# A change to a kernel

A Trainium2 kernel in raw Bass for eight cores. Each change is traced through the code before it is run; then its result is given, and at the end why.

## The inputs

From the reference program:

~~~python
kernel_name = 'mk_prb_d1_jaxref_1024_7dd415'
def setup_inputs(seed: int = 0):
    np.random.seed(seed)
    _w = jnp.asarray
    def _L0_attn_setup():
        import jax, jax.numpy as jnp
        from jax import lax
        import numpy as np
        import math
        EMBED_DIM = 1024
        NUM_HEADS = 16
        REDUCTION = 2
        key = jax.random.key(seed)
        ks = jax.random.split(key, 11)
        B, N, C = (2, 4096, EMBED_DIM)
        s = 1.0 / math.sqrt(C)
        return {'x': jax.random.normal(ks[0], (B, N, C), jnp.float32), 'q_w': jax.random.normal(ks[1], (C, C), jnp.float32) * s, 'q_b': jax.random.normal(ks[2], (C,), jnp.float32) * s, 'k_w': jax.random.normal(ks[3], (C, C), jnp.float32) * s, 'k_b': jax.random.normal(ks[4], (C,), jnp.float32) * s, 'v_w': jax.random.normal(ks[5], (C, C), jnp.float32) * s, 'v_b': jax.random.normal(ks[6], (C,), jnp.float32) * s, 'conv_w': jax.random.normal(ks[7], (C, 1, 3), jnp.float32) * 0.5, 'conv_b': jax.random.normal(ks[8], (C,), jnp.float32) * 0.1, 'out_w': jax.random.normal(ks[9], (C, C), jnp.float32) * s, 'out_b': jax.random.normal(ks[10], (C,), jnp.float32) * s}
    _L0_attn_in = _L0_attn_setup()
    def _L0_ffn_setup():
        import jax, jax.numpy as jnp
        import numpy as np
        EPS = 1e-08
        def _ternary_linear(x, w):
            alpha = jnp.mean(jnp.abs(w))
            w_t = jnp.sign(w) * (jnp.abs(w) > 0.5 * alpha).astype(w.dtype)
            w_q = w + jax.lax.stop_gradient(w_t - w)
            d = x.shape[-1]
            rms = jnp.sqrt(jnp.sum(x * x, axis=-1, keepdims=True)) / jnp.sqrt(jnp.asarray(d, x.dtype))
            x_norm = x / (rms + EPS)
            return jnp.einsum('bsd,fd->bsf', x_norm, w_q)
        key = jax.random.key(seed)
        k1, k2, k3 = jax.random.split(key, 3)
        d_model, d_ff = (1024, 4096)
        B, S = (4, 4096)
        x = jax.random.normal(k1, (B, S, d_model), dtype=jnp.float32)
        w_up = jax.random.normal(k2, (d_ff, d_model), dtype=jnp.float32) * 0.02
        w_down = jax.random.normal(k3, (d_model, d_ff), dtype=jnp.float32) * 0.02
        return {'x': x, 'w_up': w_up, 'w_down': w_down}
    _L0_ffn_in = _L0_ffn_setup()
    _d = {
        "L0_attn_x": _L0_attn_in["x"],
        "L0_attn_q_w": _L0_attn_in["q_w"],
        "L0_attn_q_b": _L0_attn_in["q_b"],
        "L0_attn_k_w": _L0_attn_in["k_w"],
        "L0_attn_k_b": _L0_attn_in["k_b"],
        "L0_attn_v_w": _L0_attn_in["v_w"],
        "L0_attn_v_b": _L0_attn_in["v_b"],
        "L0_attn_conv_w": _L0_attn_in["conv_w"],
        "L0_attn_conv_b": _L0_attn_in["conv_b"],
        "L0_attn_out_w": _L0_attn_in["out_w"],
        "L0_attn_out_b": _L0_attn_in["out_b"],
        "L0_ffn_w_up": _L0_ffn_in["w_up"],
        "L0_ffn_w_down": _L0_ffn_in["w_down"],
    }
    _x0 = _d["L0_attn_x"]
    _d["L0_attn_x"] = jax.random.normal(jax.random.fold_in(jax.random.key(seed), 1), (2, 8192, 1024), dtype=_x0.dtype)
    del _x0
    return _d
~~~

## The kernel

This version passes the check below. Parts that the changes do not touch are left out, as marked.

~~~python
import numpy as np
import ml_dtypes
from contextlib import ExitStack
import concourse.bass as bass
import concourse.mybir as mybir
from concourse.bass_utils import run_bass_kernel_spmd
F32 = mybir.dt.float32
BF16 = mybir.dt.bfloat16
AF = mybir.ActivationFunctionType
ALU = mybir.AluOpType
AX = mybir.AxisListType
S, NQ, D, H, F = 8192, 2048, 1024, 16, 4096
CKV, QTS = 512, 512
G = D // 128
FG = F // 128
KV = S // 2
KVG = KV // 128
NCH = KV // CKV
NQT = NQ // QTS
QSUB = QTS // 128
DH = D // H
SCALE = 1.0 / float(np.sqrt(DH))
NB = 4
NJC = S // (128 * NB)
NJO = NQ // (128 * NB)
NLN = NJC + NJO
CS = 2 * CKV
CW = CS + 128
NJ = CKV // 128
VROW = H * 65
WA = 2048
WT = 1024
NALPHA = 32
NTERN = 64
NBLK = G * NQT
def w_tile(w, width, it):
    rows, cols = w.shape
    if cols >= width:
        r, c = divmod(it, cols // width)
        return (w[r * 128:(r + 1) * 128, c * width:(c + 1) * width],
                [[width, 128], [1, width]])
    rpt = 128 * (width // cols)
    return (w[it * rpt:(it + 1) * rpt, :].rearrange("(a p) c -> p a c", p=128),
            [[width, 128], [cols, rpt // 128], [1, cols]])
def wait_all(eng, pairs):
    for s, v in pairs:
        eng.wait_ge(s, v)
def alpha_after(i):
    return range(min(NALPHA, 2 * i), min(NALPHA, 2 * (i + 1)))
def build_nc():
    nc = bass.Bass("TRN2", target_bir_lowering=False)
    def din(name, shape):
        return nc.dram_tensor(name, shape, F32, kind="ExternalInput")
# ... lines 54 to 62 left out
    y = nc.dram_tensor("y", [NQ, D], F32, kind="ExternalOutput")
    ident_in = nc.dram_tensor("ident", [128, 128], BF16, kind="ExternalInput")
    xn_fm_sc = nc.dram_tensor("xn_fm_sc", [D, S], BF16)
    xn_own_fm_sc = nc.dram_tensor("xn_own_fm_sc", [D, NQ], BF16)
    r1_sc = nc.dram_tensor("r1_sc", [NQ, 1], F32)
    wq_bf = nc.dram_tensor("wq_bf", [D, D], BF16)
    wk_bf = nc.dram_tensor("wk_bf", [D, D], BF16)
    wv_bf = nc.dram_tensor("wv_bf", [D, D], BF16)
    wo_bf = nc.dram_tensor("wo_bf", [D, D], BF16)
    kt_sc = nc.dram_tensor("kt_sc", [D, KV], BF16)
    vp_sc = nc.dram_tensor("vp_sc", [KV, VROW], BF16)
    wup_t_sc = nc.dram_tensor("wup_t_sc", [F, D], BF16)
    wdn_t_sc = nc.dram_tensor("wdn_t_sc", [D, F], BF16)
    wupT_sc = nc.dram_tensor("wupT_sc", [D, F], BF16)
    wdnT_sc = nc.dram_tensor("wdnT_sc", [F, D], BF16)
    es = ExitStack()
    def sb(name, shape, dt, scope=es):
        return scope.enter_context(nc.sbuf_tensor(name, shape, dt))
    def sem(name):
        return es.enter_context(nc.semaphore(name))
    def sems(name, n):
        return [sem(f"{name}{i}") for i in range(n)]
    qb_sb = sb("qb_sb", [128, G], F32)
    kb_sb = sb("kb_sb", [128, G], F32)
    vb_sb = sb("vb_sb", [128, G], F32)
    cb_sb = sb("cb_sb", [128, G], F32)
    cw_sb = sb("cw_sb", [128, 3 * G], F32)
    ones_bf = sb("ones_bf", [128, 1], BF16)
    ones_row_f = sb("ones_row_f", [1, 128], F32)
    ones_row_b = sb("ones_row_b", [1, 128], BF16)
    ob_row = sb("ob_row", [1, D], F32)
    obc = sb("obc", [128, D], F32)
    den = sb("den", [1, 1024], F32)
    rec = sb("rec", [1, 1024], F32)
    recb = sb("recb", [1, 1024], BF16)
# ... lines 98 to 107 left out
    absb = [sb(f"absb{i}", [128, WA], BF16, scope_w) for i in range(3)]
# ... lines 109 to 117 left out
    scope_kv = ExitStack()
    kwT = sb("kwT", [128, G * D], BF16, scope_kv)
    vwT = sb("vwT", [128, G * D], BF16, scope_kv)
    xnc = [sb(f"xnc{i}", [128, G * CW], BF16, scope_kv) for i in range(2)]
    xdT = [sb(f"xdT{i}", [128, G * CKV], BF16, scope_kv) for i in range(2)]
    cacc = [sb(f"cacc{i}", [128, CKV], F32, scope_kv) for i in range(2)]
    ktb = [sb(f"ktb{i}", [128, CKV], BF16, scope_kv) for i in range(2)]
    vpb = [sb(f"vpb{i}", [128, VROW], BF16, scope_kv) for i in range(2)]
    scope_kv.close()
    scope_w.close()
    attnT = sb("attnT", [128, G * NQ], BF16)
    scope_q = ExitStack()
    qTall = sb("qTall", [128, G * NQ], BF16, scope_q)
    scope_qp = ExitStack()
    qwT = sb("qwT", [128, G * D], BF16, scope_qp)
    xnT = sb("xnT", [128, G * QTS], BF16, scope_qp)
    scope_qp.close()
    scope_at = ExitStack()
    tmpn = sb("tmpn", [64, 1024], F32, scope_at)
    PTW = [sb(f"PTW{i}", [128, 1024], BF16, scope_at) for i in range(2)]
    rawb = sb("rawb", [65, 1024], F32, scope_at)
    bcsb = sb("bcsb", [64, 1024], F32, scope_at)
    ktg = [sb(f"ktg{i}", [128, KV], BF16, scope_at) for i in range(2)]
    vg = [sb(f"vg{i}", [128, KVG * 130], BF16, scope_at) for i in range(2)]
    twb = [sb(f"twb{i}", [128, WT], F32, scope_at) for i in range(2)]
    tb = [sb(f"tb{i}", [128, WT], BF16, scope_at) for i in range(2)]
    tbf = [sb(f"tbf{i}", [128, WT], BF16, scope_at) for i in range(2)]
    rtb = [sb(f"rtb{i}", [128, WT], BF16, scope_at) for i in range(2)]
    scope_at.close()
    scope_q.close()
# ... lines 148 to 151 left out
    h2s = [sb(f"h2s{i}", [128, QTS], BF16) for i in range(4)]
# ... lines 153 to 155 left out
    pW3 = es.enter_context(nc.psum_tensor("pw3", [128, 1024], F32))
    pG, pH = pW3[:, 0:512], pW3[:, 512:1024]
    pAL = [pG, pH]
    scope_t = ExitStack()
    pT = [scope_t.enter_context(nc.psum_tensor(f"pt{i}", [128, 1024], BF16))
          for i in range(2)]
    scope_t.close()
    pW = [es.enter_context(nc.psum_tensor(f"pw{i}", [128, 1024], F32))
          for i in range(3)] + [pW3]
    ps = [pW[i // 2][:, (i % 2) * 512:(i % 2) * 512 + 512] for i in range(8)]
    pE, pF = ps[4], ps[5]
    d_cast, d_small = sem("d_cast"), sem("d_small")
    v_const, p_obc, v_obc = sem("v_const"), sem("p_obc"), sem("v_obc")
    d_x, d_wa = sems("d_x", 3), sems("d_wa", 2)
    v_stat, v_aggr, a_ln, a_rs, v_nmr = (sem(n) for n in ("v_stat", "v_aggr", "a_ln", "a_rs", "v_nmr"))
    a_sq, v_r1, d_r1 = sem("a_sq"), sem("v_r1"), sem("d_r1")
    a_norm, p_tp, v_fm = sem("a_norm"), sem("p_tp"), sem("v_fm")
    d_fm = sems("d_fm", 2)
    a_abs, p_al, v_al = sem("a_abs"), sem("p_al"), sem("v_al")
    d_kvw, v_zp, v_conv = sem("d_kvw"), sem("v_zp"), sem("v_conv")
    d_xnc, d_kt, d_vp = sems("d_xnc", 2), sems("d_kt", 2), sems("d_vp", 2)
    p_k, v_k, p_v, v_v = sem("p_k"), sem("v_k"), sem("p_v"), sem("v_v")
    v_half, p_thr, v_thr = sem("v_half"), sem("p_thr"), sem("v_thr")
    d_qw, p_q, a_q = sem("d_qw"), sem("p_q"), sem("a_q")
    d_xq = sems("d_xq", 2)
    d_kv = sems("d_kv", 2)
    p_qk, a_e, p_av = sem("p_qk"), sem("a_e"), sem("p_av")
    v_raw, v_den, p_bc, v_bc, v_rcp, v_num, v_att = (
        sem(n) for n in ("v_raw", "v_den", "p_bc", "v_bc", "v_rcp", "v_num", "v_att"))
    d_tl, d_ts, d_rl, d_rs = sems("d_tl", 2), sems("d_ts", 2), sems("d_rl", 2), sems("d_rs", 2)
    v_cmp, v_tern = sem("v_cmp"), sem("v_tern")
    d_fw, d_r1r, p_b1, v_b1 = sem("d_fw"), sem("d_r1r"), sem("p_b1"), sem("v_b1")
    d_xf = sems("d_xf", 2)
    v_xn, p_up, a_g, v_h2, p_h2 = (sem(n) for n in ("v_xn", "p_up", "a_g", "v_h2", "p_h2"))
    a_l2, a_e2, v_s2, v_q2, v_rb, p_b2, v_b2 = (
        sem(n) for n in ("a_l2", "a_e2", "v_s2", "v_q2", "v_rb", "p_b2", "v_b2"))
    d_wd, d_res, d_y = sems("d_wd", 2), sems("d_res", 2), sems("d_y", 2)
    g_hs, p_dn, v_ob, v_y = sem("g_hs"), sem("p_dn"), sem("v_ob"), sem("v_y")
    SMALL = (4 * G + G + 2) * 16
    def n_slot(n, slot, of=2):
        return (n - slot + of - 1) // of
    ln_end = [(a_norm, NLN), (p_tp, NLN * NB), (v_fm, NLN * NB), (a_abs, NALPHA), (p_al, NALPHA),
              (v_al, 2), (d_fm[0], 16 * NLN // 2), (d_fm[1], 16 * NLN // 2), (d_r1, 16 * NJO)]
    kv_end = [(v_conv, 3 * G * NCH), (p_v, 8 * NCH), (v_v, 8 * NCH), (v_k, 8 * NCH),
              (d_kt[0], 16 * 4 * NCH), (d_kt[1], 16 * 4 * NCH),
              (d_vp[0], 16 * 2 * NCH), (d_vp[1], 16 * 2 * NCH), (v_thr, 6)]
    q_end = [(p_q, 8 * NQT), (a_q, 8 * NQT)]
    at_end = [(p_av, NBLK * KVG), (v_att, 2 * NBLK), (p_bc, NBLK),
              (d_rs[0], 16 * 32), (d_rs[1], 16 * 32)]
    def ln_src(i):
        return (x_ctx, xn_fm_sc, i * NB * 128) if i < NJC else (x_own, xn_own_fm_sc, (i - NJC) * NB * 128)
    w_pair = (w_up, w_down)
    def sp_program(e):
        for vec, t in ((q_b, qb_sb), (k_b, kb_sb), (v_b, vb_sb), (conv_b, cb_sb)):
# ... lines 210 to 216 left out
        for i in range(NLN):
# ... lines 218 to 223 left out
            for j in alpha_after(i):
                if j >= 2:
                    e.wait_ge(a_abs, j - 1)
                src_w, ap = w_tile(w_pair[j // 16], WA, j % 16)
                e.dma_start(out=bass.AP(wbuf[j % 2], 0, ap), in_=src_w).then_inc(d_wa[j % 2], 16)
        wait_all(e, ln_end)
        e.wait_ge(d_cast, 64)
        for wsc, t in ((wk_bf, kwT), (wv_bf, vwT)):
            for g in range(G):
                e.dma_start(out=t[:, g * D:(g + 1) * D], in_=wsc[0:D, g * 128:(g + 1) * 128],
                            transpose=True).then_inc(d_kvw, 16)
        for c in range(NCH):
            if c == 0:
                e.wait_ge(v_zp, 1)
                e.dma_start(out=bass.AP(xnc[0], 128, [[G * CW, 128], [CW, G], [1, CS]]),
                            in_=xn_fm_sc[0:D, 0:CS].rearrange("(g p) c -> p g c", p=128)
# ... lines 240 to 248 left out
        for g in range(G):
            e.dma_start(out=qwT[:, g * D:(g + 1) * D], in_=wq_bf[0:D, g * 128:(g + 1) * 128],
                        transpose=True).then_inc(d_qw, 16)
        for qt in range(NQT):
            if qt >= 1:
# ... lines 254 to 257 left out
        wait_all(e, q_end)
        for g in range(G):
            if g >= 2:
                e.wait_ge(p_av, (g - 1) * NQT * KVG)
            e.dma_start(out=ktg[g % 2][:, :], in_=kt_sc[g * 128:(g + 1) * 128, :]).then_inc(d_kv[g % 2], 16)
            e.dma_start(out=vg[g % 2][:, :],
                        in_=bass.AP(vp_sc, 2 * g * 65, [[VROW, 128], [128 * VROW, KVG], [1, 130]])
                        ).then_inc(d_kv[g % 2], 16)
            for qt in range(NQT):
                for j in range((g * NQT + qt) * 4, (g * NQT + qt) * 4 + 4):
                    b = j % 2
                    if j < NTERN:
                        if j >= 2:
                            e.wait_ge(d_ts[b], 16 * (j // 2))
                        src_w, ap = w_tile(w_pair[j // 32], WT, j % 32)
                        e.dma_start(out=bass.AP(twb[b], 0, ap), in_=src_w).then_inc(d_tl[b], 16)
                    else:
                        r = j - NTERN
# ... lines 276 to 281 left out
                        else:
                            src_t = wdn_t_sc[0:WT, (r - 32) * 128:(r - 31) * 128]
                        e.dma_start(out=rtb[b][:, :], in_=src_t, transpose=True).then_inc(d_rl[b], 16)
        wait_all(e, at_end)
        for g in range(G):
            e.dma_start(out=wupT[:, g * F:(g + 1) * F],
                        in_=wupT_sc[g * 128:(g + 1) * 128, 0:F]).then_inc(d_fw, 16)
            e.dma_start(out=owT[:, g * D:(g + 1) * D], in_=wo_bf[0:D, g * 128:(g + 1) * 128],
                        transpose=True).then_inc(d_fw, 16)
        for qt in range(NQT):
            q0 = qt * QTS
# ... lines 293 to 350 left out
        for qt in range(NQT):
# ... lines 352 to 361 left out
    def act_program(s):
        s.wait_ge(v_const, 1)
        for i in range(NLN):
            b = i % 3
            s.wait_ge(v_aggr, NB * (i + 1))
            s.activation(lnt[b][:, 0:NB], mv[b][:, 1:2 * NB:2], AF.Ln,
                         bias=epsln[:, 0:1], scale=1.0).then_inc(a_ln, 1)
            s.wait_ge(a_ln, i + 1)
            s.activation(lnt[b][:, NB:2 * NB], lnt[b][:, 0:NB], AF.Exp,
                         bias=0.0, scale=-0.5).then_inc(a_rs, 1)
            if i >= NJC:
                if i >= NJC + 3:
                    s.wait_ge(d_r1, 16 * (i - NJC - 2))
                s.activation(sqt[b][:, 0:NB], mv[b][:, 1:2 * NB:2], AF.Sqrt).then_inc(a_sq, 1)
            for sub in range(NB):
# ... lines 377 to 380 left out
                ins = s.activation(nbuf[b][:, sub * D:(sub + 1) * D], xbuf[b][:, sub * D:(sub + 1) * D],
                                   AF.Identity, bias=lnt[b][:, 2 * NB + sub:2 * NB + sub + 1],
                                   scale=lnt[b][:, NB + sub:NB + sub + 1])
            ins.then_inc(a_norm, 1)
            for j in alpha_after(i):
                s.wait_ge(d_wa[j % 2], 16 * (j // 2 + 1))
                if j >= 3:
                    s.wait_ge(p_al, j - 2)
                s.activation(absb[j % 3][:, :], wbuf[j % 2][:, :], AF.Abs).then_inc(a_abs, 1)
        wait_all(s, kv_end)
        for n in range(NQT * G):
            qt, og = divmod(n, G)
            s.wait_ge(p_q, n + 1)
            s.activation(qTall[:, og * NQ + qt * QTS:og * NQ + (qt + 1) * QTS], ps[og % 4][:, 0:QTS],
                         AF.Identity, bias=qb_sb[:, og:og + 1], scale=1.0).then_inc(a_q, 1)
        wait_all(s, q_end)
        for n in range(NBLK * KVG):
            s.wait_ge(p_qk, n + 1)
            if n >= 2:
                s.wait_ge(p_av, n - 1)
            s.activation(PTW[n % 2][:, :], pW[n % 2][:, :], AF.Exp, bias=0.0, scale=SCALE).then_inc(a_e, 1)
        wait_all(s, at_end)
        for qt in range(NQT):
            for fc in range(FG):
                n = qt * FG + fc
                s.wait_ge(p_up, n + 1)
                if qt >= 1 and fc == 0:
# ... lines 408 to 410 left out
            s.wait_ge(p_h2, FG * (qt + 1))
            s.activation(den[0:1, 0:QTS], pG[0:1, 0:QTS], AF.Ln, bias=0.0, scale=1.0).then_inc(a_l2, 1)
            s.wait_ge(a_l2, qt + 1)
            s.activation(den[0:1, 512:512 + QTS], den[0:1, 0:QTS], AF.Exp,
                         bias=0.0, scale=0.5).then_inc(a_e2, 1)
    def dve_program(v):
        v.memset(ones_bf[:, :], 1.0)
        v.memset(ones_row_f[:, :], 1.0)
        v.memset(ones_row_b[:, :], 1.0)
        v.memset(epsln[:, :], 1e-5).then_inc(v_const, 1)
        v.wait_ge(p_obc, 1)
        v.tensor_copy(obc[:, 0:512], pG[:, 0:512])
        v.wait_ge(p_obc, 2)
        v.tensor_copy(obc[:, 512:1024], pH[:, 0:512]).then_inc(v_obc, 1)
        def alpha_sum(j):
            if j % 16 == 15:
                wi = j // 16
                v.wait_ge(p_al, j + 1)
                v.reduce_sum(asum_p[wi][0:1, 0:1], pAL[wi][0:1, 0:512], axis=AX.X).then_inc(v_al, 1)
        for i in range(NLN):
            b = i % 3
# ... lines 432 to 443 left out
            v.scalar_tensor_tensor(lnt[b][:, 2 * NB:3 * NB], mv[b][:, 0:2 * NB:2], -1.0,
                                   lnt[b][:, NB:2 * NB], ALU.mult, ALU.mult).then_inc(v_nmr, 1)
            if i >= NJC:
                o = i - NJC
# ... lines 448 to 450 left out
                v.tensor_scalar(sqt[b][:, NB:2 * NB], sqt[b][:, NB:2 * NB], 1e-8, None,
                                ALU.add).then_inc(v_r1, 1)
                v.wait_ge(v_r1, 3 * o + 2)
                v.reciprocal(sqt[b][:, 2 * NB:3 * NB], sqt[b][:, NB:2 * NB]).then_inc(v_r1, 1)
            for sub in range(NB):
                n = i * NB + sub
# ... lines 457 to 461 left out
            for j in alpha_after(i):
                if j >= 2:
                    alpha_sum(j - 2)
        alpha_sum(NALPHA - 2)
        alpha_sum(NALPHA - 1)
        wait_all(v, ln_end)
        v.memset(bass.AP(xnc[0], 0, [[G * CW, 128], [CW, G], [1, 128]]), 0.0)
        v.memset(bass.AP(vpb[0], 64, [[VROW, 128], [65, H], [1, 1]]), 1.0)
        v.memset(bass.AP(vpb[1], 64, [[VROW, 128], [65, H], [1, 1]]), 1.0).then_inc(v_zp, 1)
        def conv(c):
            b = c % 2
            v.wait_ge(d_small, SMALL)
            v.wait_ge(d_xnc[b], 16 * (c // 2 + 1))
            if c >= 2:
                v.wait_ge(p_v, 8 * (c - 1))
            if c == 0:
                v.wait_ge(v_zp, 1)
            for g in range(G):
                n = 3 * (c * G + g)
                def tap(off):
                    return bass.AP(xnc[b], g * CW + off, [[G * CW, 128], [2, CKV]])
                if n >= 1:
                    v.wait_ge(v_conv, n)
                v.tensor_scalar(cacc[b][:, :], tap(127), cw_sb[:, g * 3:g * 3 + 1],
                                cb_sb[:, g:g + 1], ALU.mult, ALU.add).then_inc(v_conv, 1)
                v.wait_ge(v_conv, n + 1)
                v.scalar_tensor_tensor(cacc[1 - b][:, :], tap(128), cw_sb[:, g * 3 + 1:g * 3 + 2],
                                       cacc[b][:, :], ALU.mult, ALU.add).then_inc(v_conv, 1)
                v.wait_ge(v_conv, n + 2)
                v.scalar_tensor_tensor(xdT[b][:, g * CKV:(g + 1) * CKV], tap(129),
                                       cw_sb[:, g * 3 + 2:g * 3 + 3], cacc[1 - b][:, :],
                                       ALU.mult, ALU.add).then_inc(v_conv, 1)
        def kv_out(c):
            for og in range(G):
# ... lines 496 to 499 left out
                v.tensor_scalar(ktb[og % 2][:, :], ps[og][:, 0:CKV], kb_sb[:, og:og + 1],
                                None, ALU.add).then_inc(v_k, 1)
            for jg in range(NJ):
                for half in range(2):
                    kvg = c * NJ + jg
                    v.wait_ge(p_v, c * 8 + jg * 2 + half + 1)
                    if half == 0 and kvg >= 2:
                        v.wait_ge(d_vp[kvg % 2], 16 * (kvg // 2))
                    pb = ps[jg * 2 + half]
                    v.tensor_copy(bass.AP(vpb[kvg % 2], half * 8 * 65, [[VROW, 128], [65, 8], [1, 64]]),
                                  bass.AP(pb.tensor, pb.offset,
                                          [[pb.tensor.shape[1], 128], [64, 8], [1, 64]])).then_inc(v_v, 1)
        for c in range(NCH):
            conv(c)
            if c >= 1:
                kv_out(c - 1)
        kv_out(NCH - 1)
        for wi in range(2):
            v.wait_ge(v_al, wi + 1)
            if wi == 1:
                v.wait_ge(p_thr, 1)
            v.tensor_scalar(den[0:1, 0:1], asum_p[wi][0:1, 0:1], 0.5 / (F * D), None,
                            ALU.mult).then_inc(v_half, 1)
            v.wait_ge(p_thr, wi + 1)
            v.tensor_copy(thr_t[wi][:, :], pH[:, 0:1]).then_inc(v_thr, 1)
            v.wait_ge(v_thr, 3 * wi + 1)
            v.tensor_scalar(nthr_t[wi][:, :], thr_t[wi][:, :], -1.0, None, ALU.mult).then_inc(v_thr, 2)
        wait_all(v, kv_end)
        wait_all(v, q_end)
        def dual(x, p0, n):
            return bass.AP(x, p0 * x.shape[1], [[x.shape[1], n], [512, 2], [1, QTS]])
        def norm(blk):
            g, qt = divmod(blk, NQT)
            col = g * NQ + qt * QTS
            v.wait_ge(p_av, (blk + 1) * KVG)
            if blk >= 1:
                v.wait_ge(v_att, 2 * blk)
            v.tensor_copy(dual(rawb, 0, 65), dual(pW[2], 0, 65)).then_inc(v_raw, 1)
            v.wait_ge(v_raw, blk + 1)
            v.tensor_copy(dual(recb, 0, 1), dual(rawb, 64, 1)).then_inc(v_den, 1)
            v.wait_ge(p_bc, blk + 1)
            v.tensor_copy(dual(bcsb, 0, 64), dual(pW3, 0, 64)).then_inc(v_bc, 1)
            v.wait_ge(v_bc, blk + 1)
            v.reciprocal(dual(tmpn, 0, 64), dual(bcsb, 0, 64)).then_inc(v_rcp, 1)
            v.wait_ge(v_rcp, blk + 1)
            v.tensor_tensor(dual(bcsb, 0, 64), dual(rawb, 0, 64), dual(tmpn, 0, 64),
                            ALU.mult).then_inc(v_num, 1)
            v.wait_ge(v_num, blk + 1)
            v.tensor_scalar(attnT[0:64, col:col + QTS], bcsb[0:64, 0:QTS],
                            vb_sb[0:64, g:g + 1], None, ALU.add).then_inc(v_att, 1)
            v.tensor_scalar(attnT[64:128, col:col + QTS], bcsb[0:64, 512:512 + QTS],
                            vb_sb[64:128, g:g + 1], None, ALU.add).then_inc(v_att, 1)
        for blk in range(NBLK):
            if blk >= 1:
                norm(blk - 1)
            for j in range(blk * 4, min(NTERN, blk * 4 + 4)):
                b, wi = j % 2, j // 32
                v.wait_ge(d_tl[b], 16 * (j // 2 + 1))
# ... lines 558 to 564 left out
        norm(NBLK - 1)
        wait_all(v, at_end)
        for qt in range(NQT):
            v.wait_ge(p_b1, qt + 1)
            v.tensor_copy(bcf1a[:, qt * QTS:(qt + 1) * QTS], pH[:, 0:QTS]).then_inc(v_b1, 1)
        for qt in range(NQT):
            q0 = qt * QTS
            v.wait_ge(d_xf[qt % 2], 16 * (qt // 2 + 1))
            v.wait_ge(v_b1, NQT)
            for g in range(G):
                ins = v.tensor_mul(xnT7[:, g * QTS:(g + 1) * QTS], xnT7[:, g * QTS:(g + 1) * QTS],
                                   bcf1a[:, q0:q0 + QTS])
            ins.then_inc(v_xn, 1)
            for fc in range(FG):
                n = qt * FG + fc
# ... lines 580 to 587 left out
            v.wait_ge(v_s2, qt + 1)
            v.reciprocal(rec[0:1, 0:QTS], den[0:1, 0:QTS]).then_inc(v_q2, 1)
            v.wait_ge(v_q2, qt + 1)
            v.tensor_copy(recb[0:1, 0:QTS], rec[0:1, 0:QTS]).then_inc(v_rb, 1)
            v.wait_ge(p_b2, qt + 1)
            if qt >= 1:
                v.wait_ge(g_hs, FG * qt)
            v.tensor_copy(bcf[:, 0:QTS], pH[:, 0:QTS]).then_inc(v_b2, 1)
            for qs in range(QSUB):
                n, b = qt * QSUB + qs, qs % 2
# ... lines 598 to 607 left out
    def pe_program(t):
        t.wait_ge(d_small, SMALL)
        t.wait_ge(v_const, 1)
        t.matmul(pG[:, 0:512], ones_row_f[:, :], ob_row[0:1, 0:512], start=True, stop=True).then_inc(p_obc, 1)
        t.matmul(pH[:, 0:512], ones_row_f[:, :], ob_row[0:1, 512:1024], start=True, stop=True).then_inc(p_obc, 1)
        def alpha_mm(j):
            wi, it = divmod(j, 16)
            t.wait_ge(a_abs, j + 1)
            if j == 0:
                t.wait_ge(v_obc, 1)
            for k in range(WA // 512):
                ins = t.matmul(pAL[wi][0:1, 0:512], ones_bf[:, :], absb[j % 3][:, k * 512:(k + 1) * 512],
                               start=(it == 0 and k == 0), stop=(it == 15 and k == WA // 512 - 1))
            ins.then_inc(p_al, 1)
        for i in range(NLN):
            for sub in range(NB):
                n = i * NB + sub
                t.wait_ge(a_norm, i + 1)
                if n >= 2:
                    t.wait_ge(v_fm, n - 1)
                for g in range(G):
                    ins = t.transpose(pT[n % 2][:, g * 128:(g + 1) * 128],
                                      nbuf[i % 3][:, sub * D + g * 128:sub * D + (g + 1) * 128],
                                      ident_sb[:, :])
                ins.then_inc(p_tp, 1)
            for j in alpha_after(i):
                if j >= 2:
# ... lines 635 to 639 left out
        for c in range(NCH):
            b = c % 2
            t.wait_ge(v_conv, 3 * G * (c + 1))
            for og in range(G):
                if c >= 1:
                    t.wait_ge(v_v, (c - 1) * 8 + og + 1)
                for ic in range(G):
                    ins = t.matmul(ps[og][:, 0:CKV], kwT[:, ic * D + og * 128:ic * D + og * 128 + 128],
                                   xdT[b][:, ic * CKV:(ic + 1) * CKV], start=(ic == 0), stop=(ic == G - 1))
                ins.then_inc(p_k, 1)
            for jg in range(NJ):
                for half in range(2):
                    t.wait_ge(v_k, c * 8 + jg * 2 + half + 1)
                    for ic in range(G):
                        ins = t.matmul(ps[jg * 2 + half][:, 0:512],
                                       xdT[b][:, ic * CKV + jg * 128:ic * CKV + jg * 128 + 128],
                                       vwT[:, ic * D + half * 512:ic * D + half * 512 + 512],
                                       start=(ic == 0), stop=(ic == G - 1))
                    ins.then_inc(p_v, 1)
        t.wait_ge(v_v, 8 * NCH)
        for wi in range(2):
            t.wait_ge(v_half, wi + 1)
            if wi == 1:
                t.wait_ge(v_thr, 1)
            t.matmul(pH[:, 0:1], ones_row_f[:, :], den[0:1, 0:1], start=True, stop=True).then_inc(p_thr, 1)
        wait_all(t, kv_end)
        t.wait_ge(d_qw, 16 * G)
        for qt in range(NQT):
            t.wait_ge(d_xq[qt % 2], 16 * (qt // 2 + 1))
            for og in range(G):
                n = qt * G + og
                if n >= 4:
                    t.wait_ge(a_q, n - 3)
                for ic in range(G):
                    ins = t.matmul(ps[og % 4][:, 0:QTS], qwT[:, ic * D + og * 128:ic * D + og * 128 + 128],
                                   xnT[:, ic * QTS:(ic + 1) * QTS], start=(ic == 0), stop=(ic == G - 1))
                ins.then_inc(p_q, 1)
        t.wait_ge(a_q, 8 * NQT)
        def scores(blk, kc):
            n = blk * KVG + kc
            g, qt = divmod(blk, NQT)
            col = g * NQ + qt * QTS
            k_tile, q_tile = ktg[g % 2], qTall
            if kc == 0:
                t.wait_ge(d_kv[g % 2], 32 * (g // 2 + 1))
            if kc >= 2:
                t.wait_ge(a_e, n - 1)
            elif blk >= 1:
                t.wait_ge(a_e, blk * KVG)
            t.matmul(pW[kc % 2][:, 0:QTS], k_tile[0:64, kc * 128:(kc + 1) * 128],
                     q_tile[0:64, col:col + QTS], start=True, stop=True)
            t.matmul(pW[kc % 2][:, 512:512 + QTS], k_tile[64:128, kc * 128:(kc + 1) * 128],
                     q_tile[64:128, col:col + QTS], start=True, stop=True).then_inc(p_qk, 1)
        def values(blk, kc):
            n = blk * KVG + kc
            v_tile = vg[(blk // NQT) % 2]
            t.wait_ge(a_e, n + 1)
            if kc == 0 and blk >= 1:
                t.wait_ge(v_raw, blk)
            t.matmul(pE[0:65, 0:QTS], v_tile[:, kc * 130:kc * 130 + 65], PTW[kc % 2][:, 0:QTS],
                     start=(kc == 0), stop=(kc == KVG - 1))
            t.matmul(pF[0:65, 0:QTS], v_tile[:, kc * 130 + 65:kc * 130 + 130],
                     PTW[kc % 2][:, 512:512 + QTS],
                     start=(kc == 0), stop=(kc == KVG - 1)).then_inc(p_av, 1)
        def spread(blk):
            t.wait_ge(v_den, blk + 1)
            if blk >= 1:
                t.wait_ge(v_bc, blk)
            t.matmul(pG[0:64, 0:QTS], ones_row_b[0:1, 0:64], recb[0:1, 0:QTS], start=True, stop=True)
            t.matmul(pH[0:64, 0:QTS], ones_row_b[0:1, 0:64], recb[0:1, 512:512 + QTS],
                     start=True, stop=True).then_inc(p_bc, 1)
        for blk in range(NBLK):
            for kc in range(KVG):
                scores(blk, kc)
                if kc == 1 and blk >= 1:
                    spread(blk - 1)
                if kc >= 1:
                    values(blk, kc - 1)
            values(blk, KVG - 1)
        spread(NBLK - 1)
        wait_all(t, at_end)
        t.wait_ge(d_r1r, 16)
        for qt in range(NQT):
            if qt >= 1:
                t.wait_ge(v_b1, qt)
            t.matmul(pH[:, 0:QTS], ones_row_b[0:1, :], r1row[0:1, qt * QTS:(qt + 1) * QTS],
                     start=True, stop=True).then_inc(p_b1, 1)
        t.wait_ge(v_b1, NQT)
        t.wait_ge(d_fw, 16 * 2 * G)
        def square_sum(qt, fc):
            t.wait_ge(v_h2, qt * FG + fc + 1)
            if fc == 0 and qt >= 1:
                t.wait_ge(a_l2, qt)
            t.matmul(pG[0:1, 0:QTS], ones_bf[:, :], h2s[fc % 4][:, :],
                     start=(fc == 0), stop=(fc == FG - 1)).then_inc(p_h2, 1)
        for qt in range(NQT):
            q0 = qt * QTS
            t.wait_ge(v_xn, qt + 1)
            for fc in range(FG):
                n = qt * FG + fc
# ... lines 740 to 743 left out
                for dc in range(G):
                    ins = t.matmul(ps[fc % 4][:, 0:QTS], wupT[:, dc * F + fc * 128:dc * F + fc * 128 + 128],
                                   xnT7[:, dc * QTS:(dc + 1) * QTS], start=(dc == 0), stop=(dc == G - 1))
                ins.then_inc(p_up, 1)
                if fc >= 2:
                    square_sum(qt, fc - 2)
            square_sum(qt, FG - 2)
            square_sum(qt, FG - 1)
            t.wait_ge(v_rb, qt + 1)
            t.matmul(pH[:, 0:QTS], ones_row_b[0:1, :], recb[0:1, 0:QTS], start=True, stop=True).then_inc(p_b2, 1)
            t.wait_ge(v_b2, qt + 1)
            t.wait_ge(a_e2, qt + 1)
# ... lines 756 to 781 left out
def kernel(**inputs):
    x = np.ascontiguousarray(np.asarray(inputs["L0_attn_x"], dtype=np.float32))
    B = x.shape[0]
# ... lines 785 to 817 left out
~~~

## The check

Each version is built for the chip and then run in the instruction-level simulator with its race detector on. The run must end, and the outputs must be finite and agree with the reference within bounds. A version can fail by a data race, a semaphore race, a deadlock, NaN or inf, wrong values, a read of memory that it has not written, or a refusal by the build. The simulator fills memory that was never written with NaN and refuses most reads of bytes that still belong to an earlier tile.

## Change 1, to the kernel above

~~~diff
--- before.py
+++ after.py
@@ -27,9 +27,9 @@
 CS = 2 * CKV
 CW = CS + 128
 NJ = CKV // 128
-VROW = H * 65
 WA = 2048
 WT = 1024
+NPT = 4
 NALPHA = 32
 NTERN = 64
 NBLK = G * NQT
@@ -70,7 +70,7 @@
     wv_bf = nc.dram_tensor("wv_bf", [D, D], BF16)
     wo_bf = nc.dram_tensor("wo_bf", [D, D], BF16)
     kt_sc = nc.dram_tensor("kt_sc", [D, KV], BF16)
-    vp_sc = nc.dram_tensor("vp_sc", [KV, VROW], BF16)
+    vp_sc = nc.dram_tensor("vp_sc", [KV, D], BF16)
     wup_t_sc = nc.dram_tensor("wup_t_sc", [F, D], BF16)
     wdn_t_sc = nc.dram_tensor("wdn_t_sc", [D, F], BF16)
     wupT_sc = nc.dram_tensor("wupT_sc", [D, F], BF16)
@@ -87,7 +87,8 @@
     vb_sb = sb("vb_sb", [128, G], F32)
     cb_sb = sb("cb_sb", [128, G], F32)
     cw_sb = sb("cw_sb", [128, 3 * G], F32)
-    ones_bf = sb("ones_bf", [128, 1], BF16)
+    ones_bf = sb("ones_bf", [128, 32], BF16)
+    half_f = sb("half_f", [128, 128], F32)
     ones_row_f = sb("ones_row_f", [1, 128], F32)
     ones_row_b = sb("ones_row_b", [1, 128], BF16)
     ob_row = sb("ob_row", [1, D], F32)
@@ -122,7 +123,7 @@
     xdT = [sb(f"xdT{i}", [128, G * CKV], BF16, scope_kv) for i in range(2)]
     cacc = [sb(f"cacc{i}", [128, CKV], F32, scope_kv) for i in range(2)]
     ktb = [sb(f"ktb{i}", [128, CKV], BF16, scope_kv) for i in range(2)]
-    vpb = [sb(f"vpb{i}", [128, VROW], BF16, scope_kv) for i in range(2)]
+    vpb = [sb(f"vpb{i}", [128, D], BF16, scope_kv) for i in range(2)]
     scope_kv.close()
     scope_w.close()
     attnT = sb("attnT", [128, G * NQ], BF16)
@@ -133,12 +134,13 @@
     xnT = sb("xnT", [128, G * QTS], BF16, scope_qp)
     scope_qp.close()
     scope_at = ExitStack()
-    tmpn = sb("tmpn", [64, 1024], F32, scope_at)
-    PTW = [sb(f"PTW{i}", [128, 1024], BF16, scope_at) for i in range(2)]
-    rawb = sb("rawb", [65, 1024], F32, scope_at)
-    bcsb = sb("bcsb", [64, 1024], F32, scope_at)
+    PTW = [sb(f"PTW{i}", [128, 1024], BF16, scope_at) for i in range(NPT)]
+    rawb = sb("rawb", [128, QTS], F32, scope_at)
+    denb = sb("denb", [128, QTS], F32, scope_at)
+    recs = sb("recs", [128, QTS], F32, scope_at)
+    prod = sb("prod", [128, QTS], F32, scope_at)
     ktg = [sb(f"ktg{i}", [128, KV], BF16, scope_at) for i in range(2)]
-    vg = [sb(f"vg{i}", [128, KVG * 130], BF16, scope_at) for i in range(2)]
+    vg = [sb(f"vg{i}", [128, KVG * 128], BF16, scope_at) for i in range(2)]
     twb = [sb(f"twb{i}", [128, WT], F32, scope_at) for i in range(2)]
     tb = [sb(f"tb{i}", [128, WT], BF16, scope_at) for i in range(2)]
     tbf = [sb(f"tbf{i}", [128, WT], BF16, scope_at) for i in range(2)]
@@ -163,7 +165,7 @@
     pW = [es.enter_context(nc.psum_tensor(f"pw{i}", [128, 1024], F32))
           for i in range(3)] + [pW3]
     ps = [pW[i // 2][:, (i % 2) * 512:(i % 2) * 512 + 512] for i in range(8)]
-    pE, pF = ps[4], ps[5]
+    pNum, pDen, pSum = [ps[4], ps[5]], ps[6], ps[7]
     d_cast, d_small = sem("d_cast"), sem("d_small")
     v_const, p_obc, v_obc = sem("v_const"), sem("p_obc"), sem("v_obc")
     d_x, d_wa = sems("d_x", 3), sems("d_wa", 2)
@@ -179,9 +181,8 @@
     d_qw, p_q, a_q = sem("d_qw"), sem("p_q"), sem("a_q")
     d_xq = sems("d_xq", 2)
     d_kv = sems("d_kv", 2)
-    p_qk, a_e, p_av = sem("p_qk"), sem("a_e"), sem("p_av")
-    v_raw, v_den, p_bc, v_bc, v_rcp, v_num, v_att = (
-        sem(n) for n in ("v_raw", "v_den", "p_bc", "v_bc", "v_rcp", "v_num", "v_att"))
+    p_qk, a_e, p_av, p_den, p_sum = (sem(n) for n in ("p_qk", "a_e", "p_av", "p_den", "p_sum"))
+    v_raw, v_den, v_rcp, v_num, v_att = (sem(n) for n in ("v_raw", "v_den", "v_rcp", "v_num", "v_att"))
     d_tl, d_ts, d_rl, d_rs = sems("d_tl", 2), sems("d_ts", 2), sems("d_rl", 2), sems("d_rs", 2)
     v_cmp, v_tern = sem("v_cmp"), sem("v_tern")
     d_fw, d_r1r, p_b1, v_b1 = sem("d_fw"), sem("d_r1r"), sem("p_b1"), sem("v_b1")
@@ -200,7 +201,7 @@
               (d_kt[0], 16 * 4 * NCH), (d_kt[1], 16 * 4 * NCH),
               (d_vp[0], 16 * 2 * NCH), (d_vp[1], 16 * 2 * NCH), (v_thr, 6)]
     q_end = [(p_q, 8 * NQT), (a_q, 8 * NQT)]
-    at_end = [(p_av, NBLK * KVG), (v_att, 2 * NBLK), (p_bc, NBLK),
+    at_end = [(p_av, NBLK * KVG), (p_den, NBLK * KVG // 2), (v_att, NBLK), (p_sum, NBLK),
               (d_rs[0], 16 * 32), (d_rs[1], 16 * 32)]
     def ln_src(i):
         return (x_ctx, xn_fm_sc, i * NB * 128) if i < NJC else (x_own, xn_own_fm_sc, (i - NJC) * NB * 128)
@@ -261,7 +262,7 @@
                 e.wait_ge(p_av, (g - 1) * NQT * KVG)
             e.dma_start(out=ktg[g % 2][:, :], in_=kt_sc[g * 128:(g + 1) * 128, :]).then_inc(d_kv[g % 2], 16)
             e.dma_start(out=vg[g % 2][:, :],
-                        in_=bass.AP(vp_sc, 2 * g * 65, [[VROW, 128], [128 * VROW, KVG], [1, 130]])
+                        in_=bass.AP(vp_sc, g * 128, [[D, 128], [128 * D, KVG], [1, 128]])
                         ).then_inc(d_kv[g % 2], 16)
             for qt in range(NQT):
                 for j in range((g * NQT + qt) * 4, (g * NQT + qt) * 4 + 4):
@@ -396,9 +397,9 @@
         wait_all(s, q_end)
         for n in range(NBLK * KVG):
             s.wait_ge(p_qk, n + 1)
-            if n >= 2:
-                s.wait_ge(p_av, n - 1)
-            s.activation(PTW[n % 2][:, :], pW[n % 2][:, :], AF.Exp, bias=0.0, scale=SCALE).then_inc(a_e, 1)
+            if n >= NPT:
+                s.wait_ge(p_den, (n - NPT) // 2 + 1)
+            s.activation(PTW[n % NPT][:, :], pW[n % 2][:, :], AF.Exp, bias=0.0, scale=SCALE).then_inc(a_e, 1)
         wait_all(s, at_end)
         for qt in range(NQT):
             for fc in range(FG):
@@ -415,6 +416,9 @@
                          bias=0.0, scale=0.5).then_inc(a_e2, 1)
     def dve_program(v):
         v.memset(ones_bf[:, :], 1.0)
+        v.memset(half_f[:, :], 0.0)
+        v.memset(half_f[0:64, 0:64], 1.0 / 32.0)
+        v.memset(half_f[64:128, 64:128], 1.0 / 32.0)
         v.memset(ones_row_f[:, :], 1.0)
         v.memset(ones_row_b[:, :], 1.0)
         v.memset(epsln[:, :], 1e-5).then_inc(v_const, 1)
@@ -465,9 +469,7 @@
         alpha_sum(NALPHA - 2)
         alpha_sum(NALPHA - 1)
         wait_all(v, ln_end)
-        v.memset(bass.AP(xnc[0], 0, [[G * CW, 128], [CW, G], [1, 128]]), 0.0)
-        v.memset(bass.AP(vpb[0], 64, [[VROW, 128], [65, H], [1, 1]]), 1.0)
-        v.memset(bass.AP(vpb[1], 64, [[VROW, 128], [65, H], [1, 1]]), 1.0).then_inc(v_zp, 1)
+        v.memset(bass.AP(xnc[0], 0, [[G * CW, 128], [CW, G], [1, 128]]), 0.0).then_inc(v_zp, 1)
         def conv(c):
             b = c % 2
             v.wait_ge(d_small, SMALL)
@@ -505,10 +507,8 @@
                     v.wait_ge(p_v, c * 8 + jg * 2 + half + 1)
                     if half == 0 and kvg >= 2:
                         v.wait_ge(d_vp[kvg % 2], 16 * (kvg // 2))
-                    pb = ps[jg * 2 + half]
-                    v.tensor_copy(bass.AP(vpb[kvg % 2], half * 8 * 65, [[VROW, 128], [65, 8], [1, 64]]),
-                                  bass.AP(pb.tensor, pb.offset,
-                                          [[pb.tensor.shape[1], 128], [64, 8], [1, 64]])).then_inc(v_v, 1)
+                    v.tensor_copy(vpb[kvg % 2][:, half * 512:(half + 1) * 512],
+                                  ps[jg * 2 + half][:, 0:512]).then_inc(v_v, 1)
         for c in range(NCH):
             conv(c)
             if c >= 1:
@@ -526,29 +526,27 @@
             v.tensor_scalar(nthr_t[wi][:, :], thr_t[wi][:, :], -1.0, None, ALU.mult).then_inc(v_thr, 2)
         wait_all(v, kv_end)
         wait_all(v, q_end)
-        def dual(x, p0, n):
-            return bass.AP(x, p0 * x.shape[1], [[x.shape[1], n], [512, 2], [1, QTS]])
         def norm(blk):
             g, qt = divmod(blk, NQT)
             col = g * NQ + qt * QTS
             v.wait_ge(p_av, (blk + 1) * KVG)
             if blk >= 1:
-                v.wait_ge(v_att, 2 * blk)
-            v.tensor_copy(dual(rawb, 0, 65), dual(pW[2], 0, 65)).then_inc(v_raw, 1)
+                v.wait_ge(v_num, blk)
+            v.tensor_copy(rawb[:, :], pNum[blk % 2][:, 0:QTS]).then_inc(v_raw, 1)
+            v.wait_ge(p_den, (blk + 1) * KVG // 2)
+            if blk >= 1:
+                v.wait_ge(p_sum, blk)
+            v.tensor_copy(denb[:, :], pDen[:, 0:QTS]).then_inc(v_den, 1)
+            v.wait_ge(p_sum, blk + 1)
+            v.reciprocal(recs[:, :], pSum[:, 0:QTS]).then_inc(v_rcp, 1)
+            v.wait_ge(v_rcp, blk + 1)
             v.wait_ge(v_raw, blk + 1)
-            v.tensor_copy(dual(recb, 0, 1), dual(rawb, 64, 1)).then_inc(v_den, 1)
-            v.wait_ge(p_bc, blk + 1)
-            v.tensor_copy(dual(bcsb, 0, 64), dual(pW3, 0, 64)).then_inc(v_bc, 1)
-            v.wait_ge(v_bc, blk + 1)
-            v.reciprocal(dual(tmpn, 0, 64), dual(bcsb, 0, 64)).then_inc(v_rcp, 1)
-            v.wait_ge(v_rcp, blk + 1)
-            v.tensor_tensor(dual(bcsb, 0, 64), dual(rawb, 0, 64), dual(tmpn, 0, 64),
-                            ALU.mult).then_inc(v_num, 1)
+            if blk >= 1:
+                v.wait_ge(v_att, blk)
+            v.tensor_tensor(prod[:, :], rawb[:, :], recs[:, :], ALU.mult).then_inc(v_num, 1)
             v.wait_ge(v_num, blk + 1)
-            v.tensor_scalar(attnT[0:64, col:col + QTS], bcsb[0:64, 0:QTS],
-                            vb_sb[0:64, g:g + 1], None, ALU.add).then_inc(v_att, 1)
-            v.tensor_scalar(attnT[64:128, col:col + QTS], bcsb[0:64, 512:512 + QTS],
-                            vb_sb[64:128, g:g + 1], None, ALU.add).then_inc(v_att, 1)
+            v.tensor_scalar(attnT[:, col:col + QTS], prod[:, :], vb_sb[:, g:g + 1], None,
+                            ALU.add).then_inc(v_att, 1)
         for blk in range(NBLK):
             if blk >= 1:
                 norm(blk - 1)
@@ -616,7 +614,7 @@
             if j == 0:
                 t.wait_ge(v_obc, 1)
             for k in range(WA // 512):
-                ins = t.matmul(pAL[wi][0:1, 0:512], ones_bf[:, :], absb[j % 3][:, k * 512:(k + 1) * 512],
+                ins = t.matmul(pAL[wi][0:1, 0:512], ones_bf[:, 0:1], absb[j % 3][:, k * 512:(k + 1) * 512],
                                start=(it == 0 and k == 0), stop=(it == 15 and k == WA // 512 - 1))
             ins.then_inc(p_al, 1)
         for i in range(NLN):
@@ -675,47 +673,55 @@
                                    xnT[:, ic * QTS:(ic + 1) * QTS], start=(ic == 0), stop=(ic == G - 1))
                 ins.then_inc(p_q, 1)
         t.wait_ge(a_q, 8 * NQT)
-        def scores(blk, kc):
-            n = blk * KVG + kc
+        def scores(n):
+            blk, kc = divmod(n, KVG)
             g, qt = divmod(blk, NQT)
             col = g * NQ + qt * QTS
-            k_tile, q_tile = ktg[g % 2], qTall
-            if kc == 0:
+            k_tile = ktg[g % 2]
+            if kc == 0 and qt == 0:
                 t.wait_ge(d_kv[g % 2], 32 * (g // 2 + 1))
-            if kc >= 2:
+            if n >= 2:
                 t.wait_ge(a_e, n - 1)
-            elif blk >= 1:
-                t.wait_ge(a_e, blk * KVG)
-            t.matmul(pW[kc % 2][:, 0:QTS], k_tile[0:64, kc * 128:(kc + 1) * 128],
-                     q_tile[0:64, col:col + QTS], start=True, stop=True)
-            t.matmul(pW[kc % 2][:, 512:512 + QTS], k_tile[64:128, kc * 128:(kc + 1) * 128],
-                     q_tile[64:128, col:col + QTS], start=True, stop=True).then_inc(p_qk, 1)
-        def values(blk, kc):
-            n = blk * KVG + kc
+            t.matmul(pW[n % 2][:, 0:QTS], k_tile[0:64, kc * 128:(kc + 1) * 128],
+                     qTall[0:64, col:col + QTS], start=True, stop=True)
+            t.matmul(pW[n % 2][:, 512:512 + QTS], k_tile[64:128, kc * 128:(kc + 1) * 128],
+                     qTall[64:128, col:col + QTS], start=True, stop=True).then_inc(p_qk, 1)
+        def values(n):
+            blk, kc = divmod(n, KVG)
             v_tile = vg[(blk // NQT) % 2]
             t.wait_ge(a_e, n + 1)
-            if kc == 0 and blk >= 1:
-                t.wait_ge(v_raw, blk)
-            t.matmul(pE[0:65, 0:QTS], v_tile[:, kc * 130:kc * 130 + 65], PTW[kc % 2][:, 0:QTS],
-                     start=(kc == 0), stop=(kc == KVG - 1))
-            t.matmul(pF[0:65, 0:QTS], v_tile[:, kc * 130 + 65:kc * 130 + 130],
-                     PTW[kc % 2][:, 512:512 + QTS],
+            if kc == 0 and blk >= 2:
+                t.wait_ge(v_raw, blk - 1)
+            t.matmul(pNum[blk % 2][0:64, 0:QTS], v_tile[:, kc * 128:kc * 128 + 64],
+                     PTW[n % NPT][:, 0:QTS], start=(kc == 0), stop=(kc == KVG - 1))
+            t.matmul(pNum[blk % 2][64:128, 0:QTS], v_tile[:, kc * 128 + 64:kc * 128 + 128],
+                     PTW[n % NPT][:, 512:512 + QTS],
                      start=(kc == 0), stop=(kc == KVG - 1)).then_inc(p_av, 1)
+        def exp_sums(n):
+            blk, kc = divmod(n, KVG)
+            if kc == 1 and blk >= 1:
+                t.wait_ge(v_den, blk)
+            for quad in range(4):
+                m, hd = n - 1 + quad % 2, quad // 2
+                ins = t.matmul(pDen[quad * 32:quad * 32 + 32, 0:QTS], ones_bf[:, :],
+                               PTW[m % NPT][:, hd * 512:hd * 512 + QTS],
+                               start=(kc == 1), stop=(kc == KVG - 1))
+            ins.then_inc(p_den, 1)
         def spread(blk):
             t.wait_ge(v_den, blk + 1)
             if blk >= 1:
-                t.wait_ge(v_bc, blk)
-            t.matmul(pG[0:64, 0:QTS], ones_row_b[0:1, 0:64], recb[0:1, 0:QTS], start=True, stop=True)
-            t.matmul(pH[0:64, 0:QTS], ones_row_b[0:1, 0:64], recb[0:1, 512:512 + QTS],
-                     start=True, stop=True).then_inc(p_bc, 1)
-        for blk in range(NBLK):
-            for kc in range(KVG):
-                scores(blk, kc)
-                if kc == 1 and blk >= 1:
-                    spread(blk - 1)
-                if kc >= 1:
-                    values(blk, kc - 1)
-            values(blk, KVG - 1)
+                t.wait_ge(v_rcp, blk)
+            t.matmul(pSum[:, 0:QTS], half_f[:, :], denb[:, :], start=True, stop=True).then_inc(p_sum, 1)
+        scores(0)
+        scores(1)
+        for n in range(NBLK * KVG):
+            if n + 2 < NBLK * KVG:
+                scores(n + 2)
+            values(n)
+            if n % 2 == 1:
+                exp_sums(n)
+            if n % KVG == 2 and n > KVG:
+                spread(n // KVG - 1)
         spread(NBLK - 1)
         wait_all(t, at_end)
         t.wait_ge(d_r1r, 16)
@@ -730,7 +736,7 @@
             t.wait_ge(v_h2, qt * FG + fc + 1)
             if fc == 0 and qt >= 1:
                 t.wait_ge(a_l2, qt)
-            t.matmul(pG[0:1, 0:QTS], ones_bf[:, :], h2s[fc % 4][:, :],
+            t.matmul(pG[0:1, 0:QTS], ones_bf[:, 0:1], h2s[fc % 4][:, :],
                      start=(fc == 0), stop=(fc == FG - 1)).then_inc(p_h2, 1)
         for qt in range(NQT):
             q0 = qt * QTS
~~~

### Trace

1. The diff, hunk by hunk.
 - Constants: `VROW` goes, `NPT = 4` comes. `vp_sc` becomes [KV, D] and `vpb` becomes [128, D].
 - `ones_bf` widens to [128, 32]; `half_f` [128, 128] F32 is new.
 - `scope_at`: four `PTW`; `rawb`, `denb`, `recs`, `prod` are [128, 512] F32; `vg` has 128 columns per chunk.
 - PSUM: `pNum` = ps[4], ps[5]; `pDen` = ps[6]; `pSum` = ps[7].
 - Semaphores: `p_den`, `p_sum` in; `p_bc`, `v_bc` out; `v_att` counts one per block; `at_end` follows.
 - SP: the `vg` load has new strides. ACT: the `PTW` wait is on `p_den`.
 - DVE: three `half_f` memsets, the `vpb` ones memsets removed, a plain V copy, a new `norm`.
 - PE: `scores`, `values`, `exp_sums`, `spread` and their loop; `ones_bf[:, 0:1]` in two old matmuls.

2. V layout. `vpb` is filled by two copies of 512 columns, so all 1024 columns are written before a store, and no ones column is left to need a memset. The load `bass.AP(vp_sc, g * 128, [[D, 128], [128 * D, KVG], [1, 128]])` puts key kc*128+p, features g*128..g*128+127 at column kc*128; at g=7, kc=31 it ends at row 4095, column 1023. In bounds. The store lines of `vpb` are left out. `v_zp` still reaches 1, now on the `xnc[0]` memset that its readers need.

3. SBUF. In `scope_at`, 3*4096 + 2*2048 = 16384 bytes become 4*2048 + 4*2048 = 16384; each `vg` shrinks by 128 bytes. Permanent growth is 512 + 62 bytes, small; the total cannot be formed.

4. `PTW` reuse. Exp n writes slot n%4, last used by n-4, and waits `p_den >= (n-4)//2 + 1`. For n=4 that is 1, met by `exp_sums(1)`, which follows values(0) and values(1) on PE. For n=5 it is also 1. For n=1023 it is 510, the pair 1018, 1019. PE matmuls complete in program order by the Trainium skill's TensorE page, so one count covers both readers. Closed.

5. Score banks. `scores(n)` writes pW[n%2] after `a_e >= n-1`, so exp n-2 has read it. scores(0) and scores(1) follow `a_q >= 32`. Can PE stall ACT? At n=1 PE issues scores(3) after a_e 2, values(1), then exp_sums(1); exps 0 to 3 need no `p_den`. At n=3, scores(5) needs a_e 4, which needs no later PE work. No cycle. scores(n+2) enters a new g two chunks early; its load's own wait is for group g-2, already past.

6. `pNum`. Block 2 waits `v_raw >= 1`, so the block 0 copy has finished before bank ps[4] is rewritten; block 31 waits 30, covering block 29. DVE copies after `p_av >= (blk+1)*32`. The two heads sit at partitions 0:64 and 64:128, different quadrants, so each start flag clears only its own quadrants' bits.

7. `pDen`. `exp_sums` gives quadrants 0 and 1 head 0 (even chunk, odd chunk) and quadrants 2 and 3 head 1, each as 32 equal rows, starting at kc==1 and stopping at kc==31. Column starts 0, 32, 64, 96 with M=32 are legal tile positions. Block 1 waits `v_den >= 1`, after the DVE read of block 0. `p_den` is 16 per block, matching `(blk + 1) * KVG // 2` and 512 at the end.

8. `pSum`. `half_f` sums 64 partitions times 1/32: (32*even + 32*odd)/32 is the full denominator, on the 64 rows of that head. The zero off-diagonal blocks separate heads. `recs` then matches `rawb` row for row, and `vb_sb[:, g:g+1]` matches features g*128+p. The arithmetic is right. `spread(blk)` waits `v_den` and the previous `v_rcp`; DVE waits `p_sum`. At n=34, spread(0) runs; DVE is in norm(0), having passed `p_den >= 16`, so no cycle. The last spread is after the loop.

9. `norm` reuse on DVE. `rawb` and `recs` are rewritten after `v_num >= blk`, `denb` after `p_sum >= blk`, `prod` after `v_att >= blk`; each read after write waits on `v_raw`, `v_rcp`, `v_num`. Here even a write after a read on the same engine gets its own wait, as conv does with `v_conv`.

10. The setup memsets, taken with the same standard:
 `v.memset(half_f[:, :], 0.0)`
 `v.memset(half_f[0:64, 0:64], 1.0 / 32.0)`
 `v.memset(half_f[64:128, 64:128], 1.0 / 32.0)`
 The first writes 128 partitions by 512 bytes. The second rewrites columns 0:64 of partitions 0 to 63, and the third columns 64:128 of partitions 64 to 127. Does anything order the first with the second? None of the three has a `then_inc`, and there is no `wait_ge` between them; the only increment is `v_const`, on the later `epsln` memset. So the same bytes are written twice with only queue position between them.

11. Would engine order close it? The Trainium skill's VectorE page describes a drain between DVE ops but calls it a start-to-start gap and not a visibility fence. Its held rule makes an instruction wait when its output starts in another quadrant than the last: the third memset starts in quadrant 2 and would be held; the second starts in quadrant 0, as the first does, so nothing holds it on that ground. In the printed DVE code, other overlapping reuses are separated by semaphore waits. The values would most likely come out right, since the queue is FIFO; the exposure is to the race detector. The reader on PE is ordered by `v_const`, through the later increment.

12. Other operands. `half_f` by `denb` is F32 by F32, 512 columns, one bank. `tensor_tensor` takes two SBUF inputs both starting at partition 0. `tensor_copy` and `reciprocal` have one PSUM input each. `ones_bf[:, 0:1]` keeps the old one-column result. `at_end` counts 1024, 512, 32, 32 all equal the increments made.

13. Weighing. The attention pipeline closes in its banks, slots and counts; its tightest part, `PTW` reuse, is closed by the `p_den` wait. The one place left open is the overlapping `half_f` memsets, two writes to the same SBUF bytes with no semaphore between, met at the very start on every schedule. If the detector accepts queue order for write after write, the version would run through with right values. The forecast leans to a data race on `half_f`, with moderate confidence.

Verdict before the run: it fails with a data race (chance of passing: 42 in 100).

### Result

The version failed with a data race.

~~~text
RaceCondition: Single-core race (core 0)
WRITE(half_f) without proper synchronization with prior op WRITE(half_f) which is DVE instruction #2, but this WRITE is only synchronized with DVE instructions through #0.
Prior Instruction I-1521 : DVE Memset out=[dt.float32@half_f_set:[[128, 128], [1, 128]]] mode=Const constant=0 
Current Instruction I-1522 : DVE Memset out=[dt.float32@half_f_set:[[128, 64], [1, 64]]] mode=Const constant=1023410176 
~~~

## Trying a fix

Step 10 found it: DVE instruction #2 is I-1521, the zero memset of all `half_f`; I-1522 rewrites columns 0:64 of partitions 0 to 63, synchronized only through #0. The third memset overlaps it likewise. Zeroing only the two off-diagonal blocks removes both overlaps without a semaphore.

~~~diff
--- before.py
+++ after.py
@@ -417,5 +417,6 @@
     def dve_program(v):
         v.memset(ones_bf[:, :], 1.0)
-        v.memset(half_f[:, :], 0.0)
+        v.memset(half_f[0:64, 64:128], 0.0)
+        v.memset(half_f[64:128, 0:64], 0.0)
         v.memset(half_f[0:64, 0:64], 1.0 / 32.0)
         v.memset(half_f[64:128, 64:128], 1.0 / 32.0)
~~~

The four 64 by 64 blocks tile `half_f` exactly once, so no two memsets share a byte and every element is written. `v_const` still follows on `epsln`, and no count or space total changes. What remains is a second fault hidden by this early stop, in the bank and slot handoffs of `exp_sums`, `spread` or `norm`, or in left-out lines. The trace and a recount of those waits close, so passing is likely. Chance of passing: 85 in 100.

The patched version passed the check.

The run confirms that `half_f` filled as four disjoint blocks passes, and that the early stop hid no second fault that this check finds; the patched version was not run on a chip. The patch cures the fault: no byte is written twice, and no wait is added. It takes back no part of the change, and it adds one memset.

## Why change 1 failed

The rule comes from the message: for this detector, position on the DVE queue alone does not order two overlapping writes; the second must come after a wait or an explicit drain that covers the first one's completion, or the writes must be disjoint. Before the change each setup memset in these lines wrote a tile of its own, so none needed ordering against another.

Harm on a chip is unclear. The Trainium skill's VectorE page says that the drain does not make a same-engine read-after-write safe; these are two writes.

The trace in hindsight. The forecast was right. Step 10 decided it by asking of the setup memsets what step 9 had asked of `norm`, and step 11 rightly refused to let the drain close the question.

Recounted, these hold: the `PTW` wait of 510 at n=1023, 16 `p_den` per block and 512 in all, `spread(0)` at n=34, and 16384 bytes on both sides of `scope_at`.

Step 2 leaned on left-out `vpb` store lines. The patched version passed, which bears out the trace's view of the attention arithmetic and waits as far as the check reaches. Step 11's remark that the values would most likely come out right concerns the overlapping memsets, and no run tests it.

To carry over. When a change in raw Bass makes two DVE instructions write any of the same bytes, in setup code as much as in a loop, check that the second comes after a wait or an explicit drain that covers the first one's completion, or make the regions disjoint. A fill followed by a partial overwrite is the plainest form of this.
